# A change to a kernel

A Trainium2 kernel in raw Bass. Each change is traced through the code before it is run; then its result is given, and at the end why.

## The inputs

From the reference program:

~~~python
kernel_name = 'mk_gps_d1_gnn_r16_05cc9f'
~~~

The reference program's inputs, by name, type and shape:

~~~text
x: float32 [625, 1024]
src: int32 [20625]
dst: int32 [20625]
L0_gnn_W: float32 [1024, 1024]
L0_gnn_a: float32 [1, 2048]
L0_mix_w_qkv: float32 [3072, 1024]
L0_mix_w_out: float32 [1024, 1024]
L0_mix_b_out: float32 [1024]
L0_ffn_router_w: float32 [8, 1024]
L0_ffn_rg: float32 [8, 1024, 4096]
L0_ffn_ru: float32 [8, 1024, 4096]
L0_ffn_rd: float32 [8, 4096, 1024]
L0_ffn_sg: float32 [1024, 8192]
L0_ffn_su: float32 [1024, 8192]
L0_ffn_sd: float32 [8192, 1024]
~~~

## The kernel

This version passes the check below. Parts that the changes do not touch are left out, as marked.

~~~python
from contextlib import ExitStack
import numpy as np
import concourse.bass as bass
from concourse import mybir
F32 = mybir.dt.float32
F32R = mybir.dt.float32r
BF16 = mybir.dt.bfloat16
F16 = mybir.dt.float16
I32 = mybir.dt.int32
U32 = mybir.dt.uint32
# ... lines 11 to 16 stand in the diff
NT = N // TP
D = 1024
KT = D // P
HALF = 512
# ... lines 21 to 41 left out
RMS_EPS = float(np.finfo(np.float32).eps)
FMAX = float(np.finfo(np.float32).max)
# ... lines 44 to 50 stand in the diff
BLK = 30
NPROD = 7
STEPS = E * Q
USED0 = RING + 1
ONE = 1
A0, X0, R0 = 0, 2, 6
T_BANK = (A0 + 1, A0)
TB = (5, 6, 7)
TB_Y = (1, 5, 0)
# ... lines 60 to 64 left out
VW = P + 2
# ... lines 66 to 79 left out
B11, B21, T1, B22, T2, T3, T4 = range(NPROD)
FACTOR_TOK = (B11, T3, T2, B21, T1, T4, B22)
BLK_HI = (B11, B21, B22, T1, T3, T2, T4)
# ... lines 83 to 99 stand in the diff
    def seeded(self, j, n):
        return 2 * (n - 1) + j + 1 if self.paired else 4 * j + n
    def silus(self, j, hf):
        return self.silu_s + (2 * hf + j if self.paired else 2 * j + hf) + 1
# ... lines 104 to 110 stand in the diff
            return SPARE if self.paired and i == F_S2 else self.b0 + FACTOR_RAW[i]
# ... lines 112 to 118 stand in the diff
def build(nc, x, src, dst, W, a, w_qkv, w_out, b_out, router_w, rg, ru, rd, sg, su, sd, out):
    ctx = ExitStack()
    sems = {}
    def sem(name):
# ... lines 123 to 129 stand in the diff
        off = cursor[0] if at is None else at
        if at is None:
            cursor[0] += size
# ... lines 133 to 138 stand in the diff
    pos_u = place("pos_u", [P, 2, 8], U32)
    wts = place("wts", [TP, 2, 8], F32)
# ... lines 141 to 151 left out
    c_hi, c_lo = [None] * RING, [None] * RING
    for i in (2, 3, 4, 5, 6):
        c_hi[i] = place(f"c_hi{i}", [P, 1024], F32R)
        c_lo[i] = place(f"c_lo{i}", [P, 1024], F32R)
# ... lines 156 to 162 left out
        c_hi[i] = place(f"c_hi{i}", [P, 1024], F32R)
        c_lo[i] = place(f"c_lo{i}", [P, 1024], F32R)
# ... lines 165 to 169 left out
    sh_hi = place("sh_hi", [P, 2, NP2], F32R)
    sh_lo_at = here()
    sh_lo = place("sh_lo", [P, 2, NP2], F32R)
    s_gate = place("s_gate", [P, 2, NP2], F32, at=sh_at)
    s_up = place("s_up", [P, 2, NP2], F32, at=sh_lo_at)
# ... lines 175 to 183 left out
    cursor[0] = raw_at
# ... lines 185 to 189 left out
    cursor[0] = a_at
# ... lines 191 to 194 left out
    cursor[0] = shared_at + 2 * 16384
# ... lines 196 to 203 left out
    cursor[0] = conv_at
# ... lines 205 to 236 left out
    cursor[0] = late_at
# ... lines 238 to 248 left out
    cursor[0] = k_at
# ... lines 250 to 259 left out
    cursor[0] = tail_at
# ... lines 261 to 267 left out
    S = [place(f"S{i}", [TP, NT, E // 2, CAP], BF16, at=at) for i, at in enumerate((eout_at, eout_at))]
    assert NT * E // 2 * CAP * 2 <= 4096
    cursor[0] = hT_at
# ... lines 271 to 285 left out
    PS = [ctx.enter_context(nc.psum_tensor(f"ps{b}", [P, HALF], F32)) for b in range(8)]
# ... lines 287 to 325 left out
        t, half = divmod(j, 2)
# ... lines 327 to 337 left out
    def turned_y(j, whole=False):
        bank = PS[TB_Y[j % 3]]
# ... lines 340 to 342 left out
    def raw_at_(q, b):
        return raw[(q * BLK + b) % RAW]
    def raw_sem(q, b):
# ... lines 346 to 351 stand in the diff
            return wT_hi[g % 2][:, ks, :], wT_lo[g % 2][:, ks, :], quarter(g)[:, ks, :]
# ... lines 353 to 360 left out
    block = ctx.enter_context(nc.Block())
    @block.sync
    def _(sp):
        sp.dma_start(src_i[:, 0:EC], src[0:P * EC].rearrange("(p c) -> p c", p=P)).then_inc(sem("src_in"), 16)
        sp.wait_ge(sem("pad_set"), 2)
        sp.dma_start(src_i[0:REST, EC:ECP], src[P * EC:NE].rearrange("(p c) -> p c", p=REST)).then_inc(sem("src_in"), 16)
        sp.wait_ge(sem("src_in"), 32)
        sp.wait_ge(sem("dst_in"), 32)
        for t in range(NT):
            for rows in (slice(0, GROWS), slice(GROWS, TP)):
                sp.dma_start(resid[rows, t, :], x_t[t, rows]).then_inc(sem("x_in"), 16)
        for n, v in enumerate(loads):
            if n >= 2:
# ... lines 374 to 386 stand in the diff
                    sp.wait_ge(sem("lo_done"), count(e, q, U, U + order.at(F_S2) + 1))
# ... lines 388 to 394 stand in the diff
        step(0, 0, FIRST, slice(0, 6))
        for t in range(NT):
            sp.wait_ge(sem("y_done"), t + 1)
            for rows in (slice(0, GROWS), slice(GROWS, TP)):
# ... lines 399 to 405 stand in the diff
        for q in range(Q):
            step(E - 1, q, LAST if q == Q - 1 else STEP)
        SPLIT = (slice(0, GROWS), slice(GROWS, TP))
        for t in range(NT - 1):
            sp.wait_ge(sem("sd_added"), count(E - 1, Q - 1, 2 * NT, 2 * t + 2 + ONE))
            for rows in SPLIT:
                sp.dma_start(out_t[t, rows], resid[rows, t, :]).then_inc(sem("out_stored"), 16)
        for half in range(2):
            c = slice(half * HALF, (half + 1) * HALF)
            sp.wait_ge(sem("sd_added"), count(E - 1, Q - 1, 2 * NT, 2 * (NT - 1) + half + 1 + ONE))
            for rows in SPLIT:
                sp.dma_start(out_t[NT - 1, rows, c], resid[rows, NT - 1, c]).then_inc(sem("out_stored"), 16)
        sp.wait_ge(sem("out_stored"), 2 * 16 * (NT + 1))
    @block.gpsimd
    def _(pool):
        chain = [0]
        def link(ins):
            chain[0] += 1
            ins.then_inc(sem("pool_chain"), 1)
            pool.wait_ge(sem("pool_chain"), chain[0])
# ... lines 426 to 429 left out
        pool.wait_ge(sem("dst_in"), 32)
# ... lines 431 to 436 stand in the diff
                                     fill=0.0, base=0, channel_multiplier=1))
        link(nc.gpsimd.memset(ones_b[:], 1.0))
        link(nc.gpsimd.affine_select(out=tri[:], in_=ones_b[:], pattern=[[1, P]], compare_op=ALU.is_gt,
                                     fill=0.0, base=0, channel_multiplier=-1))
# ... lines 441 to 455 left out
        for t in range(NT):
            nc.gpsimd.tensor_tensor(resid[:, t, :], resid[:, t, :], b_bc[:], ALU.add).then_inc(sem("biased"), 1)
# ... lines 458 to 468 left out
        pool.sem_inc(sem("eout_clear"), 1)
# ... lines 470 to 487 left out
        for t in range(NT):
            for c in range(2):
                if t >= 2:
                    last = (LAST.s - 2, LAST.s - 1, LAST.s + F_S1, LAST.s + F_A22, LAST.s + F_S4,
                            LAST.s + F_S4)[2 * (t - 2) + c]
                    pool.wait_ge(sem("lo_done"), count(E - 1, Q - 1, U, U + last + 1))
# ... lines 494 to 498 left out
    def _(act):
# ... lines 500 to 536 left out
        def w_part(g, i):
# ... lines 538 to 540 left out
            hi, lo, w = weights_part(g, i)
# ... lines 542 to 555 left out
            act.wait_ge(sem("unit_used"), count(e, q, U, u + 1 - RING + USED0))
# ... lines 557 to 559 left out
            nc.scalar.copy(c_hi[u % RING][:], raw_at_(q, r)[:]).then_inc(sem("hi_done"), 1)
# ... lines 561 to 575 left out
        for half in range(2):
# ... lines 577 to 600 left out
        for half in range(2):
# ... lines 602 to 628 left out
        def copy_y(t):
            for half in range(2):
                act.wait_ge(sem("turned"), YT0 + 2 * t + half + 1)
                ps = turned_y(2 * t + half)
                for late, cols in enumerate(y_columns(t)):
                    if cols and not (half == 0 and late):
                        b = (B11, B21, None, B22)[2 * late + half]
                        nc.scalar.copy(f32(b)[:, :, cols[0]], ps[:, :, cols[1]]).then_inc(sem("y_copied"), 1)
# ... lines 637 to 641 left out
        def block_hi(b):
# ... lines 643 to 649 left out
            nc.scalar.copy(tok_hi[b][:], f32(b)).then_inc(sem("block_hi"), 1)
# ... lines 651 to 653 left out
        def logits_out(hf):
            act.wait_ge(sem("lgT_ps"), hf + 1)
            o, w = HALVES[hf]
            nc.scalar.copy(lgT[:, o:o + w], PS[hf][0:2 * E, 0:w]).then_inc(sem("lgT_out"), 1)
# ... lines 658 to 660 left out
        def step(e, q, order=STEP):
            def hi(u):
                if order.shared(u):
                    return factor_hi(e, q, order, order.seq[u - order.s])
# ... lines 665 to 671 stand in the diff
                nc.scalar.activation(r_h[b][:], PS[order.a_bank[b]][0:CAP, :], ACT.Silu).then_inc(sem("silu_done"), 1)
            def product_done(j, i):
                if j == 0:
                    act.wait_ge(sem("s_half"), count(e, q, NPROD, order.at(i) - order.s + 1))
                else:
                    act.wait_ge(sem("unit_used"), count(e, q, U, order.at(i) + 1 + USED0))
            def seed(j, n):
                a, c, b, d = order.banks[j]
                to = {TO_B: b, TO_C: c, TO_D: d}[n]
                product_done(j, {TO_B: F_A11, TO_C: F_S2, TO_D: F_S1}[n])
                nc.scalar.copy(PS[to][:, 0:HW], PS[a][:, 0:HW]).then_inc(sem("seeded"), 1)
            def keep_e7(j):
                product_done(j, F_S3)
                nc.scalar.copy(s_up[:, j, 0:HW], PS[order.banks[j][3]][:, 0:HW]).then_inc(sem("seeded"), 1)
            def silu_shared(j, hf):
# ... lines 687 to 689 left out
                nc.scalar.activation(s_gate[:, j, hf * HW:(hf + 1) * HW], PS[order.banks[j][2 + hf]][:, 0:HW],
                                     ACT.Silu).then_inc(sem("silu_done"), 1)
            def shared_seeds(j, *between):
                for f, n in zip((lambda: seed(j, TO_B), lambda: keep_e7(j), lambda: seed(j, TO_C),
# ... lines 694 to 696 left out
                    for u in n:
                        hi(u)
            def turned_hi(b):
# ... lines 700 to 705 stand in the diff
                               PS[A0 + half][:, 0:4 * CAP]).then_inc(sem("xg_hi"), 1)
            if order is LAST:
                for u in range(15):
                    hi(u)
# ... lines 710 to 775 left out
            for u in range(4):
                hi(u)
            shared_seeds(0, (), (4,), (5,), (6,))
            if q == 0:
# ... lines 780 to 795 stand in the diff
            for q in range(Q):
                step(e, q)
        for q in range(Q):
            step(E - 1, q, LAST if q == Q - 1 else STEP)
    @block.vector
    def _(dve):
        chain = [0]
        def link(ins):
            chain[0] += 1
            ins.then_inc(sem("dve_chain"), 1)
            dve.wait_ge(sem("dve_chain"), chain[0])
        V = nc.vector
# ... lines 808 to 814 left out
        V.tensor_scalar(dig_f[:], odd_i[:], HIGH - LOW, LOW, ALU.mult, ALU.add).then_inc(sem("idx"), 1)
        V.tensor_scalar(src_n[:], half_i[:], -1.0, None, ALU.mult).then_inc(sem("idx"), 1)
        V.tensor_scalar(dig_n[:], odd_i[:], LOW - HIGH, -LOW, ALU.mult, ALU.add).then_inc(sem("indices"), 1)
        dve.wait_ge(sem("iota_done"), 1)
        dve.wait_ge(sem("idx"), 5)
        def add_digits(gr, part):
            if part == 0:
                dve.wait_ge(sem("count_out"), gr * NT + NT)
            ts = slice(0, 3) if part == 0 else slice(3, NT)
            v = v_int[gr % 2][:].bitcast(U16).rearrange("p t (c two) -> p t c two", two=2)[:, ts]
            if gr == 0:
                V.tensor_copy(C[:, ts], v).then_inc(sem("counted"), 1)
            else:
                dve.wait_ge(sem("counted"), 2 * gr - 1 + part)
# ... lines 829 to 879 left out
        def first_sums():
            ra, rc, rd_, rb = [raw_at_(0, FIRST.b0 + r)[:] for r in (R_A11, R_A21, R_A22, R_A12)]
# ... lines 882 to 888 left out
            dve.wait_ge(sem("lo_done"), U + 2)
            V.tensor_tensor(ra, rs, ra, ALU.add).then_inc(sem("sums"), 1)
            V.tensor_tensor(rb, rb, rs, ALU.subtract).then_inc(sem("sums"), 1)
        def factor_sum(e, q, order, i):
            b11, b21, b22, b12 = [order.b0 + r for r in (R_A11, R_A21, R_A22, R_A12)]
            ra, rc, rd_, rb = [raw_at_(q, b)[:] for b in (b11, b21, b22, b12)]
# ... lines 895 to 900 left out
                dve.wait_ge(sem("lo_done"), count(e, q, U, U + order.s + F_S3 + 1))
# ... lines 902 to 906 left out
                dve.wait_ge(sem("lo_done"), count(e, q, U, U + order.s + F_A12 + 1))
# ... lines 908 to 912 left out
            dve.wait_ge(sem("hi_done"), count(e, q, U, u + 1))
            V.tensor_tensor(c_lo[u % RING][:], raw_at_(q, r)[:], c_hi[u % RING][:].bitcast(F32),
                            ALU.subtract).then_inc(sem("lo_done"), 1)
# ... lines 916 to 919 left out
            V.tensor_tensor(part[1], part[2], part[0].bitcast(F32), ALU.subtract).then_inc(sem("turned_lo"), 1)
        def w_part(g, i):
            dve.wait_ge(sem("w_hi"), w_parts(g, i))
            hi, lo, w = weights_part(g, i)
# ... lines 924 to 959 left out
        def k_map(half, t, g, between=None):
# ... lines 961 to 1024 left out
        for part in Q_PARTS[0] + Q_PARTS[1]:
# ... lines 1026 to 1043 left out
        dve.sem_inc(sem("lo_done"), U)
        for t in range(NT + 1):
            if t < NT:
                dve.wait_ge(sem("att_ps"), t + 1)
                banks = [PS[b][0:TP, 0:cnt * VW].rearrange("p (j c) -> p j c", j=cnt)
# ... lines 1049 to 1106 left out
        for t in (2, 3, 4):
# ... lines 1108 to 1111 left out
            cols, part = y_columns(t)[1]
# ... lines 1113 to 1198 left out
        dve.sem_inc(sem("rd_added"), 2)
        def routed_add(used, cleared):
            dve.wait_ge(sem("unit_used"), used)
            dve.wait_ge(sem("eout_clear"), cleared)
            for half in range(2):
                r = eout[:, half * HALF:(half + 1) * HALF]
                V.tensor_tensor(r, PS[R0 + half][0:CAP, :], r, ALU.add).then_inc(sem("rd_added"), 1)
# ... lines 1206 to 1209 left out
        def step(e, q, order=STEP):
            def lo(u):
                if order.shared(u):
                    return factor_lo(e, q, order, order.seq[u - order.s])
# ... lines 1214 to 1220 stand in the diff
                sums(F_S3)
                lo(order.s + F_A11)
                lo(order.s + F_S3)
                sums(F_S2)
                dve.wait_ge(sem("lo_done"), count(e, q, U, U + order.s + F_A11 + 1))
# ... lines 1226 to 1231 left out
                lo(order.s + F_S1)
                lo(order.s + F_A22)
# ... lines 1234 to 1239 stand in the diff
                if j == 0:
                    dve.wait_ge(sem("s_half"), count(e, q, NPROD, order.at(F_A22) - order.s + 1))
                else:
                    dve.wait_ge(sem("unit_used"), count(e, q, U, order.at(F_A22) + 1 + USED0))
                dve.wait_ge(sem("seeded"), count(e, q, 8, order.seeded(j, TO_D)))
                if order is FIRST and j == 0:
                    dve.wait_ge(sem("y_stored"), 2 * 16 * NT)
# ... lines 1247 to 1261 stand in the diff
                V.tensor_tensor(hT_lo[:, s], PS[T_BANK[b]][:, 0:4 * CAP], hT_hi[:, s].bitcast(F32),
                                ALU.subtract).then_inc(sem("tlo_done"), 1)
            def tokens_lo(half):
                s = slice(half * 4 * CAP, (half + 1) * 4 * CAP)
                dve.wait_ge(sem("xg_hi"), e * 2 + (half + 1))
                V.tensor_tensor(xgT_lo[:, s], PS[A0 + half][:, 0:4 * CAP], xgT_hi[:, s].bitcast(F32),
                                ALU.subtract).then_inc(sem("xgT_ready"), 1)
# ... lines 1269 to 1275 stand in the diff
                for u in range(6):
                    lo(u)
# ... lines 1278 to 1283 stand in the diff
                turned_lo(0)
                for u in range(19, 23):
# ... lines 1286 to 1306 left out
            if order is FIRST:
# ... lines 1308 to 1359 left out
                turned_lo(1)
                lo(32)
                return
# ... lines 1363 to 1369 stand in the diff
            for u in range(7, 12):
# ... lines 1371 to 1393 stand in the diff
            step(0, q, FIRST if q == 0 else STEP)
        for e in range(1, E - 1):
# ... lines 1396 to 1400 left out
    def _(pe):
        MM = nc.tensor.matmul
        TR = nc.tensor.transpose
        def turn_tokens(n, src_, j):
            if n >= len(fill_banks(n)):
                pe.wait_ge(sem("turned_lo"), n + 1 - len(fill_banks(n)))
# ... lines 1407 to 1442 left out
        def project(g, t, l_hi, l_lo, bank):
            ts = slice(t * TP, (t + 1) * TP)
            ps = PS[bank][0:TP, :]
            hi, lo = flat(wT_hi[g % 2]), flat(wT_lo[g % 2])
# ... lines 1447 to 1462 left out
                    pe.wait_ge(sem("turned_lo"), 2 * t + 2)
# ... lines 1464 to 1552 left out
                pe.wait_ge(sem("turned_lo"), OUT0 + 2)
# ... lines 1554 to 1558 left out
        pe.sem_inc(sem("unit_used"), 3)
# ... lines 1560 to 1563 left out
                    pe.wait_ge(sem("turned_lo"), OUT0 + 2 * t + 2)
# ... lines 1565 to 1571 left out
                pe.sem_inc(sem("unit_used"), USED0 - 3)
# ... lines 1573 to 1616 left out
        def step(e, q, order=STEP):
            def split(u):
                pe.wait_ge(sem("lo_done"), count(e, q, U, U + u + 1))
# ... lines 1620 to 1626 stand in the diff
                for i in parts:
                    for k in range(KT):
                        u = order.gate[b] + 4 * i + k // 2
                        if k % 2 == 0:
                            split(u)
                        c = slice((k % 2) * HALF, (k % 2 + 1) * HALF)
# ... lines 1633 to 1639 stand in the diff
                a, c, b, d = order.banks[j]
                bank = (a, d, a, b, a, c, d)
# ... lines 1642 to 1647 left out
                if i == F_S3 and order is FIRST:
                    pe.wait_ge(sem("silu_done"), count(e, q, 6, order.silus(1, 0)))
                elif i == F_S3 and j == 1:
                    pe.wait_ge(sem("silu_done"), count(e, q, 6, order.silus(0, 1)))
                if i in after:
                    pe.wait_ge(sem("seeded"), count(e, q, 8, order.seeded(j, after[i])))
                for k in range(4):
                    col = slice(k * 256 + j * P, k * 256 + (j + 1) * P)
                    m = three(PS[bank[i]][:, 0:HW], c_hi[u % RING][:, col], c_lo[u % RING][:, col],
                              tok_hi[t][:, k, :], tok_lo[t][:, k, :], k == 0 and i not in after, k == 3,
                              skip=(i in after))
                m.then_inc(sem("unit_used" if j else "s_half"), 1)
            def products(j):
                for i in order.seq:
                    product(j, i)
            def turn_inner(b):
# ... lines 1664 to 1671 stand in the diff
                pe.wait_ge(sem("tlo_done"), count(e, q, 2, ONE))
                for half in range(2):
# ... lines 1674 to 1677 left out
            def shared_down(n, tiles=(0, 1)):
                t, half = divmod(n, 2)
                if n >= 4:
                    pe.wait_ge(sem("sd_added"), count(e, q, 2 * NT, n - 3 + ONE))
                c = slice(half * HALF, (half + 1) * HALF)
                for j in tiles:
                    u = order.sd + j
                    split(u)
                    ts = slice(t * TP, (t + 1) * TP)
                    m = three(PS[X0 + n % 4][0:TP, :], sh_hi[:, j, ts], sh_lo[:, j, ts],
                              c_hi[u % RING][:, c], c_lo[u % RING][:, c], j == 0, j == 1)
                    if n == 2 * NT - 1 and j == 0:
                        m.then_inc(sem("unit_used"), 1)
                if 1 in tiles:
                    m.then_inc(sem("sd_done"), 1)
            def routed_down(k0, k1):
                for k in range(k0, k1):
                    u = order.rd + k
                    if k % 4 == 0:
                        pe.wait_ge(sem("tlo_done"), count(e, q, 2, k // 4 + 1 + ONE))
                    split(u)
                    xs = slice(k * CAP, (k + 1) * CAP)
                    for half in range(2):
# ... lines 1701 to 1707 stand in the diff
                pe.wait_ge(sem("sd_added"), count(e, q, 2 * NT, ONE))
                routed_up(1, (0,))
                pe.wait_ge(sem("h_done"), count(e, q, 2, 1 + ONE))
# ... lines 1711 to 1714 left out
                pe.wait_ge(sem("h_done"), count(e, q, 2, 2 + ONE))
                turn_inner(1)
                routed_down(2, 8)
# ... lines 1718 to 1729 stand in the diff
            pe.wait_ge(sem("sd_added"), count(e, q, 2 * NT, ONE))
            if order is FIRST:
# ... lines 1732 to 1744 left out
                product(0, F_S4)
                product(1, F_A22)
# ... lines 1747 to 1758 stand in the diff
                        turn_expert()
                    shared_down(n, (1,) if n < 4 else (0, 1))
# ... lines 1761 to 1767 left out
                pe.wait_ge(sem("sd_added"), count(e, q, 2 * NT, 2 * NT + ONE))
                routed_up(1, (0,))
                pe.wait_ge(sem("h_done"), count(e, q, 2, 1 + ONE))
# ... lines 1771 to 1774 left out
                pe.wait_ge(sem("h_done"), count(e, q, 2, 2 + ONE))
# ... lines 1776 to 1781 left out
            pe.wait_ge(sem("rd_added"), count(e, q, 2, 2))
            products(1)
# ... lines 1784 to 1799 stand in the diff
            for q in range(Q):
                step(e, q)
# ... lines 1802 to 1812 left out
def kernel(**inputs):
    import numpy as _np
# ... lines 1815 to 1821 stand in the diff
        arrays[f"in_{name}"] = v
        args.append(nc.dram_tensor(f"in_{name}", v.shape, _mybir.dt.from_np(v.dtype), kind="ExternalInput").ap())
    res = nc.dram_tensor("out_0", (N, D), _mybir.dt.float32, kind="ExternalOutput").ap()
# ... lines 1825 to 1827 left out
~~~

## The check

Each version is built for the chip and then run in the instruction-level simulator with its race detector on. The run must end, and the outputs must be finite and agree with the reference within bounds. A version can fail by a data race, a semaphore race, a deadlock, NaN or inf, wrong values, a read of memory that it has not written, or a refusal by the build. The simulator fills memory that was never written with NaN and refuses most reads of bytes that still belong to an earlier tile.

## Change 1, to the kernel above

~~~diff
--- before.py
+++ after.py
@@ -11,6 +11,8 @@
 ALU = mybir.AluOpType
 ACT = mybir.ActivationFunctionType
 AXX = mybir.AxisListType.X
+DMA_SCRATCH = 4096
+LOW_SBUF = DMA_SCRATCH + 128
 P = 128
 N = 625
 TP = 125
@@ -44,7 +46,6 @@
 SLOPE = 0.1
 Q = 4
 RING = 7
-UNITS = 33
 U = 35
 TOGETHER = 2
 RAW = 8
@@ -83,17 +84,24 @@
 BLK_LO = (B11, B21, B22, T1, T3, T2, T4)
 BANKS = ((X0, X0 + 1, X0 + 2, X0 + 3), (R0, R0 + 1, X0 + 2, X0 + 3))
 TO_B, TO_E7, TO_C, TO_D = 1, 2, 3, 4
+DOWN_A, DOWN_B, DOWN_C, DOWN_D = (2, 6), (3, 0), (4, 7), (5, 1)
+DOWN_LAST = (7, 4)
+(D_P1A, D_P1B, D_TA, D_TB, D_P7A, D_P7B, D_P6A, D_P6B, D_P2A, D_P2B, D_P5A, D_P5B, D_P4A, D_P4B, D_P3A,
+ D_P3B) = range(1, 17)
 SPARE = 7
 class Order:
-    def __init__(self, s, gate, sd, rd, a_bank, seq=tuple(range(NPROD)), banks=BANKS, paired=False):
+    def __init__(self, s, gate, sd, rd, a_bank, seq=tuple(range(NPROD)), banks=BANKS, paired=False, sd_units=2):
         self.s, self.gate, self.sd, self.rd = s, gate, sd, rd
+        self.sd_units = sd_units
+        self.units = 31 + sd_units
+        self.down_before, self.after_down = (1, 3) if sd_units == 4 else (0, 1) if s < sd < gate[0] else (None, 0)
         self.a_bank, self.seq, self.banks, self.paired = a_bank, seq, banks, paired
-        self.a_end = (gate[0] + 8, gate[1] + 8)
+        self.a_end = (gate[0] + 4, gate[1] + 4) if sd_units == 4 else (gate[0] + 8, gate[1] + 8)
         self.silu_s, self.silu_r = (0, 4) if s < gate[0] else (2, 0)
         self.b0 = self.block(s)
         last = {R_A11: F_S1, R_A22: F_A22, R_A12: F_S4, R_A21: F_S4}
         self.last_unit = [self.at(last[b - self.b0]) if self.b0 <= b < self.b0 + 4 else
-                          next(u for u in range(UNITS) if not self.shared(u) and self.block(u) == b)
+                          max(u for u in range(self.units) if not self.shared(u) and self.block(u) == b)
                           for b in range(BLK)]
     def at(self, i):
         return self.s + self.seq.index(i)
@@ -104,7 +112,11 @@
     def shared(self, u):
         return self.s <= u < self.s + NPROD
     def block(self, u):
-        return u if u <= self.s else u - (NPROD - 4)
+        if u <= self.s:
+            return u
+        if u < self.sd + 2 or self.sd_units == 2:
+            return u - (NPROD - 4)
+        return u - (NPROD - 4) - 2
     def raw(self, u):
         if self.shared(u):
             i = self.seq[u - self.s]
@@ -112,7 +124,7 @@
         return self.block(u)
 def count(e, q, per_step, n):
     return e * (Q * per_step) + (q * per_step + n)
-STEP = Order(s=0, gate=(7, 15), sd=23, rd=25, a_bank=(A0, R0))
+STEP = Order(s=0, gate=(7, 19), sd=15, rd=27, a_bank=(A0, X0), sd_units=4)
 FIRST = Order(s=0, sd=7, gate=(9, 17), rd=25, a_bank=(A0, X0), seq=(F_A11, F_A12, F_S3, F_S2, F_S1, F_A22, F_S4),
               banks=((X0, X0 + 1, X0 + 2, X0 + 3), (R0, R0 + 1, X0 + 3, X0 + 2)), paired=True)
 LAST = Order(s=24, gate=(0, 8), sd=31, rd=16, a_bank=(A0, X0))
@@ -123,7 +135,7 @@
         if name not in sems:
             sems[name] = ctx.enter_context(nc.semaphore(name))
         return sems[name]
-    cursor = [16512]
+    cursor = [LOW_SBUF]
     def place(name, shape, dt, at=None):
         size = int(np.prod(shape[1:])) * mybir.dt.size(dt)
         size = (size + 31) // 32 * 32
@@ -133,6 +145,12 @@
         return nc.alloc_sbuf_tensor_at(name, shape, dt, offset=off)
     def here():
         return cursor[0]
+    hs_hi = place("hs_hi", [P, 4, 2, TP], F32R)
+    hs_at = here()
+    hs_lo = place("hs_lo", [P, 4, 2, TP], F32R)
+    hs = place("hs", [P, 4, 2, TP], F32, at=hs_at)
+    p7 = place("p7", [TP, 2, HALF], F32)
+    cursor[0] = max(cursor[0], 16512)
     resid = place("resid", [TP, NT, D], F32)
     ident = place("ident", [P, P], F32)
     iotaslot = place("iotaslot", [TP, E], F32)
@@ -346,6 +364,11 @@
         return sem(f"raw_in{(q * BLK + b) % RAW}")
     def raw_full(e, q, b):
         return e * (16 * Q * BLK // RAW) + 16 * ((q * BLK + b) // RAW + 1)
+    def pair_tokens(buf, j, side):
+        return buf[:, j, 0:4 * TP].rearrange("p (a two n) -> p a two n", a=2, two=2)[:, :, side, :]
+    def kept_tokens(buf, j):
+        tiles = buf[:, j, 0:N].rearrange("p (t n) -> p t n", t=NT)
+        return tiles[:, 0:NT:2, :] if j == 0 else tiles
     def weights_part(g, i):
         ks = slice(2 * i, 2 * i + 2)
         if by_columns(g):
@@ -374,13 +397,13 @@
                 sp.wait_ge(sem("w_lo"), w_parts(2 * n - 3, 3))
             d = wl[n % 2][:].rearrange("p (k n) -> p k n", k=v.shape[1])
             sp.dma_start(d, v).then_inc(sem(f"wl_in{n % 2}"), 16)
-        def step(e, q, order=STEP, part=slice(None)):
+        def step(e, q, order=STEP, part=slice(None), before=STEP):
             gate, up = sg_v[e * Q + q], su_v[e * Q + q]
             shared = [gate[:, 0:4, :], up[:, 0:4, :], up[:, 4:8, :], gate[:, 4:8, :]]
             inner = [v[e, q * 2 + b][:, 2 * i:2 * i + 2, :] for b in range(2) for v in (rg_v, ru_v) for i in range(4)]
             down = [rd_v[e, q][:, k:k + 1, :] for k in range(8)]
             over = [sd_v[e * Q + q][:, k:k + 1, :] for k in range(2)]
-            blocks = {STEP: shared + inner + over + down, FIRST: shared + over + inner + down,
+            blocks = {STEP: shared + inner[0:8] + over + inner[8:16] + down, FIRST: shared + over + inner + down,
                       LAST: inner + down + shared + over}[order]
             for b, v in list(enumerate(blocks))[part]:
                 if order is FIRST and b == SPARE:
@@ -388,7 +411,7 @@
                 elif b >= RAW:
                     sp.wait_ge(sem("lo_done"), count(e, q, U, U + order.last_unit[b - RAW] + 1))
                 else:
-                    sp.wait_ge(sem("lo_done"), count(e, q, U, STEP.last_unit[b - RAW + BLK] + 1))
+                    sp.wait_ge(sem("lo_done"), count(e, q, U, before.last_unit[b - RAW + BLK] + 1))
                 sp.dma_start(raw_at_(q, b)[:].rearrange("p (k n) -> p k n", k=v.shape[1]),
                              v).then_inc(raw_sem(q, b), 16)
         sp.wait_ge(sem("fe_used"), FE_Q + 2 * PAIRS)
@@ -399,7 +422,7 @@
                 sp.dma_start(y_rows_t[t, rows], y[rows, t, :]).then_inc(sem("y_stored"), 16)
         step(0, 0, FIRST, slice(6, BLK))
         for q in range(1, Q):
-            step(0, q)
+            step(0, q, before=FIRST if q == 1 else STEP)
         with sp.Fori(1, E - 1) as e:
             for q in range(Q):
                 step(e, q)
@@ -431,6 +454,7 @@
         pool.dma_start(a_bc[:], a[0, :].partition_broadcast(TP)).then_inc(sem("a_in"), 16)
         pool.dma_start(rw_in[:], router_w).then_inc(sem("rw_in"), 16)
         link(nc.gpsimd.memset(tok_cur[:], 0))
+        link(nc.gpsimd.memset(p7[:], 0.0))
         nc.gpsimd.memset(pos_u[:], 0).then_inc(sem("pos_clear"), 1)
         link(nc.gpsimd.memset(ones[:], 1.0))
         link(nc.gpsimd.affine_select(out=ident[:], in_=ones[:], pattern=[[-1, P]], compare_op=ALU.is_equal,
@@ -665,7 +689,10 @@
                 r = order.raw(u)
                 act.wait_ge(raw_sem(q, r), raw_full(e, q, r))
                 act.wait_ge(sem("unit_used"), count(e, q, U, u + 1 - RING + USED0))
-                nc.scalar.copy(c_hi[u % RING][:], raw_at_(q, r)[:]).then_inc(sem("hi_done"), 1 + (U - UNITS) * (u == UNITS - 1))
+                if order is STEP and u in (order.sd + 2, order.sd + 3):
+                    act.wait_ge(sem("down_sums"), count(e, q, 4, 2 * (u - order.sd - 1)))
+                nc.scalar.copy(c_hi[u % RING][:], raw_at_(q, r)[:]).then_inc(
+                    sem("hi_done"), 1 + (U - order.units) * (u == order.units - 1))
             def silu_routed(b):
                 act.wait_ge(sem("unit_used"), count(e, q, U, order.a_end[b] + USED0))
                 act.wait_ge(sem("tlo_done"), count(e, q, 2, ONE))
@@ -700,6 +727,23 @@
                 act.wait_ge(sem("t_done"), count(e, q, 2, b + 1))
                 nc.scalar.copy(hT_hi[:, b * 4 * CAP:(b + 1) * 4 * CAP],
                                PS[T_BANK[b]][:, 0:4 * CAP]).then_inc(sem("thi_done"), 1)
+            def inner_hi(j):
+                act.wait_ge(sem("sh_mult"), count(e, q, 2, j + 1 + ONE))
+                nc.scalar.copy(kept_tokens(sh_hi, j), kept_tokens(s_up, j)).then_inc(sem("h_hi"), 1)
+            def inner_sums_hi():
+                act.wait_ge(sem("h_sums"), count(e, q, 4, 4))
+                nc.scalar.copy(hs_hi[:], hs[:]).then_inc(sem("h_hi"), 1)
+            def down_seed(n):
+                p = n % 2
+                act.wait_ge(sem("down_ps"), count(e, q, 16, (D_P1A, D_P1B, D_P6A, D_P6B, D_P5A, D_P5B)[n]))
+                if n == 1:
+                    act.wait_ge(sem("silu_done"), count(e, q, 6, order.silu_r + 1))
+                if n in (2, 3):
+                    act.wait_ge(sem("sd_added"), count(e, q, 2 * NT, (2, 1)[n - 2] + ONE))
+                if n in (4, 5):
+                    act.wait_ge(sem("p7_added"), count(e, q, 2, n - 3))
+                to = (DOWN_B, DOWN_C, DOWN_D)[n // 2][p]
+                nc.scalar.copy(PS[to][0:TP, :], PS[DOWN_A[p]][0:TP, :]).then_inc(sem("down_seeded"), 1)
             def tokens_hi(half):
                 act.wait_ge(sem("xgT_ps"), e * 2 + (half + 1))
                 nc.scalar.copy(xgT_hi[:, half * 4 * CAP:(half + 1) * 4 * CAP],
@@ -780,16 +824,31 @@
                 tokens_hi(0)
                 tokens_hi(1)
             shared_seeds(1, (7,), (8,), (9,), (10,), (11, 12), (13,))
-            for u in range(14, 21):
+            inner_hi(0)
+            inner_hi(1)
+            hi(14)
+            inner_sums_hi()
+            for u in range(15, 17):
                 hi(u)
             silu_routed(0)
-            for u in range(21, 30):
+            for u in range(17, 22):
+                hi(u)
+            down_seed(0)
+            down_seed(1)
+            hi(22)
+            for n in range(2, 6):
+                down_seed(n)
+            for u in range(23, 30):
                 hi(u)
             turned_hi(0)
             silu_routed(1)
+            for u in range(30, 32):
+                hi(u)
             turned_hi(1)
-            for u in range(30, 33):
+            for u in range(32, 35):
                 hi(u)
+        act.sem_inc(sem("h_hi"), 3)
+        act.sem_inc(sem("down_seeded"), 6)
         for q in range(Q):
             step(0, q, FIRST if q == 0 else STEP)
         with act.Fori(1, E - 1) as e:
@@ -1214,7 +1273,7 @@
                 r = order.raw(u)
                 dve.wait_ge(sem("hi_done"), count(e, q, U, u + 1))
                 V.tensor_tensor(c_lo[u % RING][:], raw_at_(q, r)[:], c_hi[u % RING][:].bitcast(F32),
-                                ALU.subtract).then_inc(sem("lo_done"), 1 + (U - UNITS) * (u == UNITS - 1))
+                                ALU.subtract).then_inc(sem("lo_done"), 1 + (U - order.units) * (u == order.units - 1))
             def sums(i):
                 factor_sum(e, q, order, i)
             def factors(between=None):
@@ -1234,6 +1293,7 @@
                 lo(order.s + F_S4)
             def routed_inner(b):
                 dve.wait_ge(sem("silu_done"), count(e, q, 6, order.silu_r + b + 1))
+                dve.wait_ge(sem("unit_used"), count(e, q, U, order.gate[b] + 8 + USED0))
                 V.tensor_tensor(r_h[b][:], PS[order.a_bank[b] + 1][0:CAP, :], r_h[b][:], ALU.mult).then_inc(sem("h_done"), 1)
             def shared_up(j):
                 a, c, b, d = order.banks[j]
@@ -1247,15 +1307,55 @@
                 V.tensor_tensor(s_up[:, j, HW:NP2], PS[a][:, 0:HW], s_up[:, j, 0:HW], ALU.add).then_inc(sem("s_up"), 1)
                 dve.wait_ge(sem("s_up"), count(e, q, 4, 2 * j + 1 + ONE))
                 V.tensor_tensor(s_up[:, j, 0:HW], PS[c][:, 0:HW], s_up[:, j, 0:HW], ALU.add).then_inc(sem("s_up"), 1)
-            def shared_inner(j):
+            def shared_mult(j):
                 dve.wait_ge(sem("silu_done"), count(e, q, 6, order.silus(j, 1)))
                 dve.wait_ge(sem("s_up"), count(e, q, 4, 2 * j + 2 + ONE))
                 V.tensor_tensor(s_up[:, j, :], s_up[:, j, :], s_gate[:, j, :], ALU.mult).then_inc(sem("sh_mult"), 1)
+            def shared_inner(j):
+                shared_mult(j)
                 dve.wait_ge(sem("sh_mult"), count(e, q, 2, j + 1 + ONE))
                 V.tensor_copy(sh_hi[:, j, :], s_up[:, j, :]).then_inc(sem("sh_hi_done"), 1)
-                dve.wait_ge(sem("sh_hi_done"), count(e, q, 2, j + 1))
+                dve.wait_ge(sem("sh_hi_done"), 2 * (order is LAST) + j + 1)
                 V.tensor_tensor(sh_lo[:, j, :], s_up[:, j, :], sh_hi[:, j, :].bitcast(F32),
+                                ALU.subtract).then_inc(sem("sh_ready"), 1 + j)
+            def inner_sums():
+                dve.wait_ge(sem("sh_mult"), count(e, q, 2, 2 + ONE))
+                l0, r0, l1, r1 = [pair_tokens(s_up, j, side) for j in range(2) for side in range(2)]
+                V.tensor_tensor(hs[:, 0], r0, r1, ALU.add).then_inc(sem("h_sums"), 1)
+                V.tensor_tensor(hs[:, 2], l0, r0, ALU.subtract).then_inc(sem("h_sums"), 1)
+                dve.wait_ge(sem("h_sums"), count(e, q, 4, 1))
+                V.tensor_tensor(hs[:, 1], hs[:, 0], l0, ALU.subtract).then_inc(sem("h_sums"), 1)
+                dve.wait_ge(sem("h_sums"), count(e, q, 4, 3))
+                V.tensor_tensor(hs[:, 3], l1, hs[:, 1], ALU.subtract).then_inc(sem("h_sums"), 1)
+            def inner_lo(j):
+                dve.wait_ge(sem("h_sums"), count(e, q, 4, 4))
+                dve.wait_ge(sem("h_hi"), count(e, q, 3, j + 1))
+                V.tensor_tensor(kept_tokens(sh_lo, j), kept_tokens(s_up, j), kept_tokens(sh_hi, j).bitcast(F32),
                                 ALU.subtract).then_inc(sem("sh_ready"), 1)
+            def inner_sums_lo():
+                dve.wait_ge(sem("h_hi"), count(e, q, 3, 3))
+                V.tensor_tensor(hs_lo[:], hs[:], hs_hi[:].bitcast(F32), ALU.subtract).then_inc(sem("sh_ready"), 1)
+            def down_sums():
+                b = order.block(order.sd)
+                ra, rb = raw_at_(q, b), raw_at_(q, b + 1)
+                b11, b12, b21, b22 = [r[:, c * HALF:(c + 1) * HALF] for r in (ra, rb) for c in range(2)]
+                dve.wait_ge(sem("lo_done"), count(e, q, U, U + order.sd + 1))
+                V.tensor_tensor(b11, b12, b11, ALU.subtract).then_inc(sem("down_sums"), 1)
+                dve.wait_ge(raw_sem(q, b + 1), raw_full(e, q, b + 1))
+                dve.wait_ge(sem("down_sums"), count(e, q, 4, 1))
+                V.tensor_tensor(b12, b22, b12, ALU.subtract).then_inc(sem("down_sums"), 1)
+                dve.wait_ge(sem("lo_done"), count(e, q, U, U + order.sd + 2))
+                dve.wait_ge(sem("down_sums"), count(e, q, 4, 2))
+                V.tensor_tensor(b22, b22, b11, ALU.subtract).then_inc(sem("down_sums"), 1)
+                dve.wait_ge(sem("down_sums"), count(e, q, 4, 3))
+                V.tensor_tensor(b21, b21, b22, ALU.subtract).then_inc(sem("down_sums"), 1)
+            def down_add(bank, at, t, half):
+                r = resid[:, t, half * HALF:(half + 1) * HALF]
+                dve.wait_ge(sem("down_ps"), count(e, q, 16, at))
+                V.tensor_tensor(r, PS[bank][0:TP, :], r, ALU.add).then_inc(sem("sd_added"), 1)
+            def p7_add(p):
+                dve.wait_ge(sem("down_ps"), count(e, q, 16, (D_P7A, D_P7B)[p]))
+                V.tensor_tensor(p7[:, p, :], PS[DOWN_D[p]][0:TP, :], p7[:, p, :], ALU.add).then_inc(sem("p7_added"), 1)
             def turned_lo(b):
                 s = slice(b * 4 * CAP, (b + 1) * 4 * CAP)
                 dve.wait_ge(sem("thi_done"), count(e, q, 2, b + 1))
@@ -1269,7 +1369,7 @@
             def shared_add(n):
                 t, half = divmod(n, 2)
                 r = resid[:, t, half * HALF:(half + 1) * HALF]
-                dve.wait_ge(sem("sd_done"), count(e, q, 2 * NT, n + 1))
+                dve.wait_ge(sem("sd_done"), 2 * NT * (order is LAST) + n + 1)
                 V.tensor_tensor(r, PS[X0 + n % 4][0:TP, :], r, ALU.add).then_inc(sem("sd_added"), 1)
             cleared = e + (1 if q == 0 else 2)
             if order is LAST:
@@ -1278,6 +1378,10 @@
                 routed_add(count(e, q, U, USED0), cleared)
                 for u in range(6, 15):
                     lo(u)
+                for p in range(2):
+                    for half in range(2):
+                        r = resid[:, 2 * p + 1, half * HALF:(half + 1) * HALF]
+                        link(V.tensor_tensor(r, p7[:, p, :], r, ALU.add))
                 routed_inner(0)
                 for u in range(15, 19):
                     lo(u)
@@ -1363,7 +1467,7 @@
             factors()
             routed_add(count(e, q, U, USED0), cleared)
             shared_up(0)
-            shared_inner(0)
+            shared_mult(0)
             if q == 0:
                 tokens_lo(0)
                 tokens_lo(1)
@@ -1371,23 +1475,46 @@
                 lo(u)
             shared_up(1)
             lo(12)
-            shared_inner(1)
-            for u in range(13, 21):
+            shared_mult(1)
+            inner_sums()
+            lo(13)
+            inner_lo(0)
+            inner_lo(1)
+            lo(14)
+            inner_sums_lo()
+            for u in range(15, 17):
                 lo(u)
+            down_sums()
             routed_inner(0)
-            for u in range(21, 27):
+            for u in range(17, 20):
                 lo(u)
-            for n in range(2 * NT):
-                shared_add(n)
-                if n < 3:
-                    lo(27 + n)
-                if n == 3:
-                    routed_inner(1)
-                if n == 4:
-                    turned_lo(0)
+            down_add(DOWN_LAST[0], D_TA, NT - 1, 0)
+            lo(20)
+            down_add(DOWN_LAST[1], D_TB, NT - 1, 1)
+            p7_add(0)
+            p7_add(1)
+            lo(21)
+            for p in range(2):
+                down_add(DOWN_B[p], (D_P2A, D_P2B)[p], 2 * p, 0)
+            lo(22)
+            for p in range(2):
+                dve.wait_ge(sem("down_seeded"), count(e, q, 6, 5 + p))
+                down_add(DOWN_A[p], (D_P5A, D_P5B)[p], 2 * p + 1, 1)
+            for p in range(2):
+                down_add(DOWN_C[p], (D_P4A, D_P4B)[p], 2 * p + 1, 0)
+            for p in range(2):
+                down_add(DOWN_D[p], (D_P3A, D_P3B)[p], 2 * p, 1)
+            for u in range(23, 30):
+                lo(u)
+            turned_lo(0)
+            routed_inner(1)
+            for u in range(30, 32):
+                lo(u)
             turned_lo(1)
-            for u in range(30, 33):
+            for u in range(32, 35):
                 lo(u)
+        for name, n in (("down_sums", 4), ("h_sums", 4), ("p7_added", 2)):
+            dve.sem_inc(sem(name), n)
         for name in ("h_done", "sh_mult", "sh_ready", "s_up", "tlo_done", "sd_added"):
             dve.sem_inc(sem(name), ONE)
         for q in range(Q):
@@ -1620,7 +1747,7 @@
             def three(out_, l_hi, l_lo, r_hi, r_lo, first, last, used=False, skip=False):
                 m = MM(out_, l_hi, r_hi, start=first, stop=False, skip_group_check=skip)
                 if used:
-                    m.then_inc(sem("unit_used"), 1)
+                    m.then_inc(sem("unit_used"), used)
                 MM(out_, l_hi, r_lo, start=False, stop=False, skip_group_check=skip)
                 return MM(out_, l_lo, r_hi, start=False, stop=last, skip_group_check=skip)
             def routed_up(b, parts=(0, 1)):
@@ -1633,7 +1760,7 @@
                         xs = slice(k * CAP, (k + 1) * CAP)
                         m = three(PS[order.a_bank[b] + i][0:CAP, :], xgT_hi[:, xs], xgT_lo[:, xs],
                                   c_hi[u % RING][:, c], c_lo[u % RING][:, c], k == 0, k == KT - 1,
-                                  used=(order is FIRST and b == 0 and i == 0 and k == 0))
+                                  used=(order.after_down if b == order.down_before and i == 0 and k == 0 else 0))
                         if k % 2:
                             m.then_inc(sem("unit_used"), 1)
             def product(j, i):
@@ -1664,8 +1791,6 @@
                 for k in range(4):
                     m = TR(PS[T_BANK[b]][:, k * CAP:(k + 1) * CAP], r_h[b][:, k * P:(k + 1) * P],
                            ident[0:CAP, 0:CAP])
-                    if b == 1 and k == 0 and order is STEP:
-                        m.then_inc(sem("unit_used"), 1)
                 m.then_inc(sem("t_done"), 1)
             def turn_expert():
                 pe.wait_ge(sem("xg_in"), e * 16 + 16)
@@ -1701,7 +1826,51 @@
                         c = slice(half * HALF, (half + 1) * HALF)
                         m = three(PS[R0 + half][0:CAP, :], hT_hi[:, xs], hT_lo[:, xs],
                                   c_hi[u % RING][:, c], c_lo[u % RING][:, c], k == 0, k == 7)
-                    m.then_inc(sem("unit_used"), 1 + (U - UNITS) * (u == UNITS - 1))
+                    m.then_inc(sem("unit_used"), 1 + (U - order.units) * (u == order.units - 1))
+            def down_product(bank, l_hi, l_lo, u, half, first, last=True, added=None):
+                c = slice(half * HALF, (half + 1) * HALF)
+                return three(PS[bank][0:TP, :], l_hi, l_lo, c_hi[u % RING][:, c], c_lo[u % RING][:, c], first, last,
+                             skip=not first if added is None else added)
+            def plain(j, t):
+                ts = slice(t * TP, (t + 1) * TP)
+                return sh_hi[:, j, ts], sh_lo[:, j, ts]
+            def shared_down_products():
+                s0, s1, s2, s3 = range(order.sd, order.sd + 4)
+                done = sem("down_ps")
+                def mixed(i, p):
+                    return hs_hi[:, i, p, :], hs_lo[:, i, p, :]
+                pe.wait_ge(sem("silu_done"), count(e, q, 6, 4))
+                pe.wait_ge(sem("sh_ready"), count(e, q, 3, 3 + ONE))
+                split(s0)
+                for p in range(2):
+                    down_product(DOWN_A[p], *plain(0, 2 * p), s0, 0, True).then_inc(done, 1)
+                split(s1)
+                for half in range(2):
+                    for j, u in enumerate((s0, s1)):
+                        m = down_product(DOWN_LAST[half], *plain(j, NT - 1), u, half, j == 0, j == 1, False)
+                        if half == 1 and j == 0:
+                            m.then_inc(sem("unit_used"), 1)
+                    m.then_inc(done, 1)
+                split(s2)
+                for p in range(2):
+                    if p == 1:
+                        pe.wait_ge(sem("h_done"), count(e, q, 2, 1 + ONE))
+                    down_product(DOWN_D[p], *mixed(2, p), s2, 1, True).then_inc(done, 1)
+                split(s3)
+                for p in range(2):
+                    pe.wait_ge(sem("down_seeded"), count(e, q, 6, 1 + p))
+                    down_product(DOWN_A[p], *mixed(1, p), s3, 1, False).then_inc(done, 1)
+                for p in range(2):
+                    down_product(DOWN_B[p], *plain(1, 2 * p), s1, 0, False).then_inc(done, 1)
+                for p in range(2):
+                    pe.wait_ge(sem("down_seeded"), count(e, q, 6, 3 + p))
+                    down_product(DOWN_A[p], *mixed(0, p), s2, 0, False).then_inc(done, 1)
+                for p in range(2):
+                    down_product(DOWN_C[p], *plain(1, 2 * p + 1), s3, 0, False).then_inc(done, 1)
+                for p in range(2):
+                    pe.wait_ge(sem("down_seeded"), count(e, q, 6, 5 + p))
+                    m = down_product(DOWN_D[p], *mixed(3, p), s1, 1, False)
+                    m.then_inc(done, 1)
             if order is LAST:
                 pe.wait_ge(sem("tlo_done"), count(e, q, 2, ONE))
                 routed_up(0)
@@ -1718,12 +1887,12 @@
                 products(0)
                 pe.wait_ge(sem("rd_added"), count(e, q, 2, 4))
                 products(1)
-                pe.wait_ge(sem("sh_ready"), count(e, q, 2, 1 + ONE))
+                pe.wait_ge(sem("sh_ready"), count(e, q, 3, 1 + ONE))
                 for n in range(4):
                     if n >= 2:
                         pe.wait_ge(sem("silu_done"), count(e, q, 6, order.silu_s + n + 1))
                     shared_down(n, (0,))
-                pe.wait_ge(sem("sh_ready"), count(e, q, 2, 2 + ONE))
+                pe.wait_ge(sem("sh_ready"), count(e, q, 3, 3 + ONE))
                 for n in range(2 * NT):
                     shared_down(n, (1,) if n < 4 else (0, 1))
                 return
@@ -1747,12 +1916,12 @@
                 product(1, F_S4)
                 pe.wait_ge(sem("S_first"), 1)
                 slot_tokens(True, range(1))
-                pe.wait_ge(sem("sh_ready"), count(e, q, 2, 1 + ONE))
+                pe.wait_ge(sem("sh_ready"), count(e, q, 3, 1 + ONE))
                 for n in range(4):
                     if n == 2:
                         pe.wait_ge(sem("silu_done"), count(e, q, 6, order.silus(1, 1)))
                     shared_down(n, (0,))
-                pe.wait_ge(sem("sh_ready"), count(e, q, 2, 2 + ONE))
+                pe.wait_ge(sem("sh_ready"), count(e, q, 3, 3 + ONE))
                 for n in range(2 * NT):
                     if n == 8:
                         pe.wait_ge(sem("tok_done"), 1)
@@ -1784,16 +1953,18 @@
             pe.wait_ge(sem("xgT_ready"), e * 2 + 2)
             pe.wait_ge(sem("tlo_done"), count(e, q, 2, ONE))
             routed_up(0)
-            pe.wait_ge(sem("s_up"), count(e, q, 4, 4 + ONE))
-            routed_up(1)
+            shared_down_products()
+            pe.wait_ge(sem("sd_added"), count(e, q, 2 * NT, 5 + ONE))
+            routed_up(1, (0,))
             pe.wait_ge(sem("h_done"), count(e, q, 2, 1 + ONE))
+            pe.wait_ge(sem("sd_added"), count(e, q, 2 * NT, 2 * NT + ONE))
             turn_inner(0)
-            pe.wait_ge(sem("sh_ready"), count(e, q, 2, 2 + ONE))
-            for n in range(2 * NT):
-                shared_down(n)
+            routed_up(1, (1,))
+            routed_down(0, 4)
             pe.wait_ge(sem("h_done"), count(e, q, 2, 2 + ONE))
             turn_inner(1)
-            routed_down(0, 8)
+            routed_down(4, 8)
+        pe.sem_inc(sem("down_ps"), 16)
         for q in range(Q):
             step(0, q, FIRST if q == 0 else STEP)
         for e in range(1, E - 1):
@@ -1815,7 +1986,7 @@
     import concourse.bacc as _bacc
     from concourse import mybir as _mybir
     from concourse.bass_utils import run_bass_kernel_spmd as _run
-    nc = _bacc.Bacc("TRN2", target_bir_lowering=False, num_devices=1)
+    nc = _bacc.Bacc("TRN2", target_bir_lowering=False, num_devices=1, dynamic_dma_scratch_size=DMA_SCRATCH)
     arrays, args = {}, []
     for name in _INS:
         v = _np.ascontiguousarray(laid_out(name, _np.asarray(inputs[name])))
~~~

### Trace

1. The diff in order.
- Constants: `DMA_SCRATCH=4096`, `LOW_SBUF=4224`, bank pairs `DOWN_A..D`, `DOWN_LAST`, and 16 `D_` positions. `UNITS` goes.
- `Order`: `sd_units`, `units`, `after_down`, shorter `a_end`, new `block`. STEP becomes gate (7,19), sd 15, rd 27.
- Buffers `hs_hi`, `hs_lo`/`hs`, `p7` are placed low, and Pool clears `p7`.
- SP: new block order and `before`.
- ACT: `inner_hi`, `inner_sums_hi`, `down_seed`, new sequence.
- DVE: `shared_mult`, `inner_sums`, `down_sums`, `down_add`, `p7_add`, final p7 adds, initial increments.
- PE: `shared_down_products`, new tail, `sh_ready` counted by 3. The DMA scratch is set to 4096.

2. Space. 4224 + 4000 (`hs_hi`) + 4000 (`hs_lo`) + 4096 (`p7`) = 16320, below 16512, where `resid` still starts. The old base was 16384+128 and the new one is 4096+128, so the scratch does not meet `hs_hi`. Is 4096 bytes enough for Pool's descriptors? The Trainium skill (hang debugging) names too many descriptors for the carveout as a hang cause but gives no figure for this size, so a small risk stays.

3. Unit map. `block(15..18)` = 12,13,12,13; `block(19)`=14; `block(26)`=21; `block(27)`=22; `block(34)`=29. SP's list is shared 0-3, inner 4-11, over 12-13, inner 14-21, down 22-29, so they agree. `last_unit` takes the maximum: 17 for block 12, 18 for block 13. Blocks 20 and 21 therefore wait for the transformed reads. For (0,1), `before=FIRST` gives units 25..32. For FIRST itself the STEP default reaches at most 35, met by `sem_inc(lo_done, U)`.

4. Does `unit_used` total 35 per STEP? Products of j=1 give 7, `routed_up(0)` 8 (15), s0 one (16), the first matmul of `routed_up(1)` three (19), its units 8 (27), down 8 (35). It does. The three are posted by a later matmul, and matmuls complete in program order, so s1..s3 are free. `hi_done` and `lo_done` add `U - order.units` = 0 for STEP and 2 for FIRST and LAST.

5. Other counts. `sh_ready`: 1+1+1 in STEP, 1+2 in `shared_inner`. `sd_added`: five pairs make 10. `down_ps` 16, `down_seeded` 6, `h_hi` 3, `h_sums` 4, `down_sums` 4 and `p7_added` 2 are each pre-incremented for FIRST. `sh_hi_done` and `sd_done` move only in FIRST and LAST, matching `2 * (order is LAST)` and `2 * NT * (order is LAST)`.

6. Algebra. `pair_tokens` gives l0=A11, r0=A21, l1=A12, r1=A22. `hs` = A21+A22, that minus A11, A11-A21, A12-S2. `down_sums` leaves unit 17 = (B12-B11, B22-B12) and unit 18 = (B21-T2, T2). The bank A chain is P1, +P6, +P5. B = P1+P2 is C11. C = P1+P6-P4, D = P1+P6+P5+P3 is C12. P7 belongs to both halves of tile 2p+1, and LAST adds `p7[:, p]` to both. The signs and tiles agree.

7. Aliases. `hs` shares `hs_lo`, and `s_up` shares `sh_lo`. Could `inner_lo(0)` destroy values `inner_sums` needs? It waits for `h_sums` 4 and `h_hi` j+1. `inner_hi(j)` overwrites `s_gate[:, j]` only after `sh_mult` j+1. `kept_tokens` for j=0 writes tiles 0,2,4, just those `plain(0, ...)` reads. `p7` is written first by Pool's memset, linked ahead of Pool's later signals.

8. Raw sums. b11 is rewritten after lo(15), b22 after lo(16); each dependent sum waits for its predecessor. ACT hi(17) waits for 2 and hi(18) for 4.

9. PSUM races. PE's entry waits on `silu_done` 4 and `sh_ready` 3 clear the readers of 2,3,4,5,6,7. Bank 1 (P7B) waits for `h_done` 1; bank 0's seed waits for the routed silu. Seed 2 into 4 waits for TB's add (`sd_added` 2), seed 3 into 7 for TA's (1). Seeds 4 and 5 wait for `p7_added` 1, 2. DVE's read of A waits for `down_seeded` 5+p, so ACT and DVE never share the bank there. `routed_up(1,(0,))` writes bank 2 after add 5, which is DOWN_A[0]. Banks 1, 3, 6, 7 and 0 follow the wait for all ten adds.

10. Written bits. By the Trainium skill (PSUM), ACT's seed does not set them and a start matmul clears a whole bank in its quadrants. C's banks 4,7 were written at full width by TB, TA; D's 5,1 by P7; A's by P1. B's 3 and 0 get no start here. Bank 0 was written full width by `routed_up(0)` on CAP partitions, after transposes that had cleared it. Do partitions CAP..124 hold set bits? The skill says bits are set per quadrant, so any CAP above 96 covers them. CAP is not printed; the S assertion `NT * E // 2 * CAP * 2 <= 4096` gives about 102 at E=8, and a capacity near 98 would fit. Bank 7 already takes a seeded product after `routed_down` starts it on CAP partitions. Bank 3 keeps full-width bits from FIRST's `shared_down` and `routed_up(1)`. This is not fully provable from the printed lines.

11. Deadlock. ACT hi(22) needs s0 free, after TB's first part, which needs only units 15,16. DVE lo(22) follows that. P7B needs `routed_inner(0)`, which precedes lo(17) on DVE but needs only `routed_up(0)`. In the tail hi(29) needs 23, reached by the gate half. `routed_inner(1)` needs 27, from `routed_up(1,(1,))`, ahead of `routed_down(0,4)`. Then lo(30), split(30), `turn_inner(1)`, turned 1, hi(32) needing 26: no cycle.

12. The earlier silu waits only for gate+4, and the added wait for gate+8 in `routed_inner` protects the up bank. The next step's banks 2,3 are behind `h_done` 2.

13. Weighed: no certain fault appears. The riskiest access is the accumulation onto seeded bank 0, closed by `routed_up(0)`'s full-width start if CAP exceeds 96. The smaller DMA scratch is second. The forecast is a pass.

Verdict before the run: it passes the check (chance of passing: 80 in 100).

### Result

The version passed the check. It also gave the right result on a Trainium2 chip.

## Why change 1 passed

A near version failed with a data race:

~~~text
PsumBankConflict: PSUM bank conflict (core 0): DVE READ(ps1) and the earlier PE WRITE(ps1) both use PSUM bank 1, partitions 0-31, and nothing orders them: the earlier instruction is PE instruction #3126 and engine DVE is only synchronized with PE instructions through #3102.
Prior Instruction I-15036 :  PE Matmult out=[dt.float32@ps1_set:[[512, 97], [1, 512]]] in=[dt.float32r@c_hi0_105_set+512:[[1024, 128], [1, 512]], dt.float32r@xgT_lo_115_set+679:[[776, 128], [1, 97]]] start_tensor_calc=False stop_tensor_calc=True tile_size=(128, 128) tile_position=(0, 0)  update:S[unit_used]++1
[cut]
~~~

From that version to this one (the hunks that bear on the fault; 5 others are left out):

~~~diff
--- before.py
+++ after.py
@@ -1293,4 +1294,5 @@
             def routed_inner(b):
                 dve.wait_ge(sem("silu_done"), count(e, q, 6, order.silu_r + b + 1))
+                dve.wait_ge(sem("unit_used"), count(e, q, U, order.gate[b] + 8 + USED0))
                 V.tensor_tensor(r_h[b][:], PS[order.a_bank[b] + 1][0:CAP, :], r_h[b][:], ALU.mult).then_inc(sem("h_done"), 1)
             def shared_up(j):
~~~

The break could most easily come where `a_end` now ends at `gate[0] + 4`. `silu_routed(0)` may then run once the gate half of `routed_up(0)` is done, while PE still writes the up half into bank A0+1 = 1. `routed_inner(0)` reads that bank. In this version it first executes `dve.wait_ge(sem("unit_used"), count(e, q, U, order.gate[b] + 8 + USED0))`, which covers units 7 to 14.

The near version lacks that line. The write in its message uses `c_hi0` and `xgT_lo` at +679 = 7 × 97, so k = 7 and unit 14 (14 % 7 = 0): the last up matmul. DVE is synchronized through #3102, and 3126 - 3102 = 24 = 8 k × 3 matmuls, exactly the up half. The DVE instruction is not named in the printed part, but `routed_inner(0)` fits: it reads `PS[A0 + 1]`, and without the added line its silu wait reaches PE only to the end of the gate half. Before the change `a_end` was `gate[0] + 8`, so the silu wait gave this order.

The rule comes from the message and the Trainium skill's PSUM page: two engines on one bank and quadrant need an order.

The near version also lacks STEP's three extra `unit_used` increments. It would post 32 of 35 and likely hang in a later step.

The trace in hindsight. The forecast was right. Step 12 decided it, naming the wait for gate+8 that protects the up bank; step 4 rightly counted 15, 16, 19, 27, 35. Step 10 rested on an unprinted CAP and an assumed E = 8; the message's 97 partitions exceed 96, so four quadrants are written. It also leaned on left-out product lines. The simulator pass and the correct chip result settle the doubts on written bits and on the 4096-byte scratch for this kernel. Step 13 ranked the seeded bank as riskiest, while the near run shows the up-bank read was the place that broke.

To carry over. When a semaphore threshold is lowered so that one engine may start earlier, check every later access that relied on the old threshold through that engine, and find the wait that now covers the other PSUM bank.
